# A change to a kernel

A Trainium2 kernel in Tile for eight cores. Each change is traced through the code before it is run; then its result is given, and at the end why.

## The inputs

From the reference program:

~~~python
kernel_name = 'mk_adj_preln_d1_adj_r2_b501fa'
_drawn_inputs = setup_float32
def setup_float32(seed: int=0):
    np.random.seed(seed)
    _w = jnp.asarray
    def _rec_inputs():
        import jax
        import jax.numpy as jnp
        _gk = jax.random.key(0)
        x = 7.22e-05 + 1 * jax.random.normal(jax.random.fold_in(_gk, 1), (4096, 512), jnp.float32)
        _w = (1.0 + jnp.arange(4096, dtype=jnp.float32)) ** (-0.5)
        _w = _w / _w.mean()
        _pij = jnp.clip(0.000488281 * _w[:, None] * _w[None, :], 0.0, 1.0)
        _a = jax.random.uniform(jax.random.fold_in(_gk, 2), (4096, 4096)) < _pij
        _af = _a.astype(jnp.float32)
        adj = _af
        return (x, adj)
    x, adj = _rec_inputs()
    def _L0_gnn_setup():
        import jax, jax.numpy as jnp
        import numpy as np
        N = 4096
        D = 512
        key = jax.random.key(0)
        ks = jax.random.split(key, 13)
        w_scale = 1.0 / np.sqrt(D)
        inp = {'query': jax.random.normal(ks[0], (N, D), dtype=jnp.float32), 'key': jax.random.normal(ks[1], (N, D), dtype=jnp.float32), 'value': jax.random.normal(ks[2], (N, D), dtype=jnp.float32), 'adj_matrix': jax.random.randint(ks[3], (N, N), 0, 2).astype(jnp.float32), 'Wq': jax.random.normal(ks[4], (D, D), dtype=jnp.float32) * w_scale, 'bq': jax.random.normal(ks[5], (D,), dtype=jnp.float32) * 0.01, 'Wk': jax.random.normal(ks[6], (D, D), dtype=jnp.float32) * w_scale, 'bk': jax.random.normal(ks[7], (D,), dtype=jnp.float32) * 0.01, 'Wv': jax.random.normal(ks[8], (D, D), dtype=jnp.float32) * w_scale, 'bv': jax.random.normal(ks[9], (D,), dtype=jnp.float32) * 0.01, 'Wm': jax.random.normal(ks[10], (D, D), dtype=jnp.float32) * w_scale, 'bm': jax.random.normal(ks[11], (D,), dtype=jnp.float32) * 0.01}
        return inp
    _L0_gnn_all = _L0_gnn_setup()
    _L0_gnn_in = {k: v for k, v in _L0_gnn_all.items() if k in ('key', 'value', 'Wq', 'bq', 'Wk', 'bk', 'Wv', 'bv', 'Wm', 'bm')}
    del _L0_gnn_all
    return {'x': x, 'adj': adj, 'L0_gnn_key': _L0_gnn_in['key'], 'L0_gnn_value': _L0_gnn_in['value'], 'L0_gnn_Wq': _L0_gnn_in['Wq'], 'L0_gnn_bq': _L0_gnn_in['bq'], 'L0_gnn_Wk': _L0_gnn_in['Wk'], 'L0_gnn_bk': _L0_gnn_in['bk'], 'L0_gnn_Wv': _L0_gnn_in['Wv'], 'L0_gnn_bv': _L0_gnn_in['bv'], 'L0_gnn_Wm': _L0_gnn_in['Wm'], 'L0_gnn_bm': _L0_gnn_in['bm']}
def setup_float32(seed=0):
    import zlib
    import numpy as np
    out = dict(_drawn_inputs(seed))
    spreads = {}
    factors = {'L0_gnn_bq': 62.074, 'L0_gnn_bk': 64.0, 'L0_gnn_bv': 7.201, 'L0_gnn_bm': 6.729}
    for name, (base, spread) in spreads.items():
        noise = np.random.default_rng([zlib.crc32(name.encode()), seed]).standard_normal(out[name].shape)
        drawn = base * np.exp(spread * noise) if base else spread * noise
        out[name] = jnp.asarray(drawn.astype(out[name].dtype))
    for name, factor in factors.items():
        out[name] = (out[name] * factor).astype(out[name].dtype)
    return out
def setup_inputs():
    return {k: jnp.asarray(v).astype(jnp.bfloat16) for k, v in setup_float32(0).items()}
~~~

## The kernel

This version passes the check below.

~~~python
from contextlib import ExitStack
import numpy as np
from concourse import mybir, bass
from concourse.masks import make_identity
BF = mybir.dt.bfloat16
F32 = mybir.dt.float32
I32 = mybir.dt.int32
ALU = mybir.AluOpType
ACT = mybir.ActivationFunctionType
AX = mybir.AxisListType
ENG = mybir.EngineType
N = 4096
D = 512
NT = 4
SC = 2e5 / 64.0
BIT30 = 0x40000000
BIGBITS = int(np.float32(2e14).view(np.int32))
GROUPS = [list(range(8))]
def input_shard_spec():
    ax = ("core_a", "core_b", "hbm")
    row = (ax, None)
    return {"x": row, "adj": row, "L0_gnn_key": row, "L0_gnn_value": row, "L0_gnn_Wm": row, "L0_gnn_bm": (ax,)}
def kernel(tc, ins, outs):
    nc = tc.nc
    x, adj, key, value = ins["x"], ins["adj"], ins["L0_gnn_key"], ins["L0_gnn_value"]
    Wq, Wk, Wv, Wm = (ins["L0_gnn_W" + c] for c in "qkvm")
    bq, bk, bv, bm = (ins["L0_gnn_b" + c] for c in "qkvm")
    out = outs[0]
    out_v = out[:, :].rearrange("(r t p) o -> t p r o", r=8, t=NT, p=128)
    with ExitStack() as es:
        pool = lambda name, bufs: es.enter_context(tc.sbuf_pool(name=name, bufs=bufs))
        ppool = lambda name, bufs: es.enter_context(tc.psum_pool(name=name, bufs=bufs))
        cst = pool("cst", 1)
        wp = pool("wp", 1)
        adjp = pool("adjp", 3)
        ttp = pool("ttp", 6)
        mkp = pool("mkp", 2)
        pp = pool("pp", 4)
        ptp = pool("ptp", 4)
        sm = pool("sm", 4)
        yp = pool("yp", 2)
        rcv = pool("rcv", 2)
        ps_s = ppool("ps_s", 2)
        ps_t = ppool("ps_t", 2)
        ps_y = ppool("ps_y", 2)
        def ctile(shape, dt, name):
            return cst.tile(shape, dt, name=name)
        wq = wp.tile([128, 4, D], BF, name="wq", tag="w0")
        wk = wp.tile([128, 4, D], BF, name="wk", tag="w1")
        wm = ctile([64, D], BF, "wm")
        xt = ctile([128, NT, D], BF, "xt")
        kin = wp.tile([128, 4, D], BF, name="kin", tag="w2")
        bqs = ctile([128, 4], BF, "bqs")
        bks = ctile([128, 4], BF, "bks")
        bvs = ctile([128, 4], BF, "bvs")
        bms = ctile([1, 64], BF, "bms")
        ident = ctile([128, 128], BF, "ident")
        ones = ctile([1, 128], BF, "ones")
        mhalf = ctile([128, NT], F32, "mhalf")
        adjt = {}
        for t in range(NT):
            adjt[t] = None
        def load_adj(t, eng):
            adjt[t] = adjp.tile([128, N], BF, name="adjt", tag="adjt")
            eng.dma_start(out=adjt[t][:], in_=adj[t * 128:(t + 1) * 128, :])
        kp = [ctile([128, 8, D], BF, "kp%d" % u) for u in range(4)]
        vp = [ctile([128, 8, D], BF, "vp%d" % u) for u in range(4)]
        bal = ctile([128, 8, 256], BF, "bal")
        cal = ctile([128, 8, 64], BF, "cal")
        A = ctile([128, 4, D], BF, "A")
        kpay = [ctile([128, D], BF, "kpay%d" % u) for u in range(4)]
        vpay = [ctile([128, D], BF, "vpay%d" % u) for u in range(4)]
        bpay = ctile([128, 256], BF, "bpay")
        cpay = ctile([128, 64], BF, "cpay")
        w4 = lambda w: w[:, :].rearrange("(p ob) i -> p ob i", ob=4)
        b4 = lambda b: b[:].rearrange("(p ob) -> p ob", ob=4)
        r4 = lambda a: a[:, :].rearrange("(t p) d -> p t d", p=128)
        with tc.manual_schedule(engines={ENG.PE, ENG.SP, ENG.Pool, ENG.Activation, ENG.DVE}):
            wv = wp.tile([128, 4, D], BF, name="wv", tag="w3")
            sl2 = lambda a: slice(2 * a, 2 * a + 2)
            nc.sync.dma_start(out=wq[:, 0, :], in_=w4(Wq)[:, 0, :])
            nc.scalar.dma_start(out=wk[:, 0, :], in_=w4(Wk)[:, 0, :])
            nc.sync.dma_start(out=wq[:, 1, :], in_=w4(Wq)[:, 1, :])
            nc.scalar.dma_start(out=wk[:, 1, :], in_=w4(Wk)[:, 1, :])
            nc.sync.dma_start(out=xt[:, sl2(0), :], in_=r4(x)[:, sl2(0), :])
            nc.scalar.dma_start(out=bqs[:], in_=b4(bq))
            nc.sync.dma_start(out=wq[:, 2, :], in_=w4(Wq)[:, 2, :])
            nc.scalar.dma_start(out=wk[:, 2, :], in_=w4(Wk)[:, 2, :])
            nc.sync.dma_start(out=wq[:, 3, :], in_=w4(Wq)[:, 3, :])
            nc.scalar.dma_start(out=wk[:, 3, :], in_=w4(Wk)[:, 3, :])
            nc.sync.dma_start(out=kin[:], in_=r4(key))
            nc.scalar.dma_start(out=bks[:], in_=b4(bk))
            nc.sync.dma_start(out=xt[:, sl2(1), :], in_=r4(x)[:, sl2(1), :])
            nc.sync.dma_start(out=wv[:], in_=w4(Wv))
            nc.sync.dma_start(out=wm[:], in_=Wm[:, :])
            tab = ctile([128, 1], F32, "tab")
            nc.vector.memset(tab[:], 0.0)
            nc.scalar.activation(out=tab[:], in_=tab[:], func=ACT.Exp)
            hot = vpay[3]
            nc.vector.memset(hot[:], 0.0)
            nc.vector.memset(ones[:], 1.0)
            nc.vector.memset(mhalf[:], -0.5)
            def warm(n):
                ps = ps_s.tile([128, D], F32, name="pswarm", tag="pss")
                for i in range(n):
                    nc.tensor.matmul(ps[:], lhsT=hot[:, 0:128], rhs=hot[:], start=True, stop=True)
            st = ctile([128, NT, 6], F32, "st")
            mv = ctile([128, NT, 2], F32, "mv")
            rstd = ctile([128, NT], F32, "rstd")
            ve = ctile([128, NT], F32, "ve")
            h = vpay
            hT = ctile([128, 4, NT * 128], BF, "hT")
            def ln_stats(t0):
                for t in (t0, t0 + 1):
                    nc.vector.bn_stats(out=st[:, t, :], in_=xt[:, t, :])
                for t in (t0, t0 + 1):
                    nc.vector.bn_aggr(out=mv[:, t, :], in_=st[:, t, :])
                sl = slice(t0, t0 + 2)
                nc.vector.tensor_scalar(out=ve[:, sl], in0=mv[:, sl, 1], scalar1=1e-5, scalar2=None, op0=ALU.add)
                nc.gpsimd.tensor_tensor(out=rstd[:, sl], in0=ve[:, sl], in1=mhalf[:, sl], op=ALU.pow)
            def ln_h(t0):
                for t in (t0, t0 + 1):
                    nc.vector.tensor_scalar(out=h[t][:], in0=xt[:, t, :], scalar1=mv[:, t, 0:1], scalar2=rstd[:, t:t + 1], op0=ALU.subtract, op1=ALU.mult)
            qT = ctile([128, 4, NT * 128], BF, "qT")
            qbs = ctile([128, 4], F32, "qbs")
            cc_ = ctile([128, 4], BF, "cc_")
            s_sb = ctile([128, NT], F32, "s_sb")
            c_sb = ctile([128, 1], F32, "c_sb")
            wmT = ctile([128, 4, 64], BF, "wmT")
            vcopy = nc.vector.tensor_copy
            acopy = nc.scalar.copy
            psA = {}
            def a_ob(ob):
                for ib in range(4):
                    if ob == 0:
                        pl, tg = (ps_t, "pst") if ib < 2 else (ps_y, "psy")
                        psA[ib] = pl.tile([128, D], F32, name="psA", tag=tg)
                    nc.tensor.matmul(psA[ib][:], lhsT=wq[:, ob, ib * 128:(ib + 1) * 128], rhs=wk[:, ob, :], start=ob == 0, stop=ob == 3)
                    if ob == 3:
                        acopy(out=A[:, ib, :], in_=psA[ib][:])
            def key_T(u, evac, pl=ps_s, tg="pss"):
                ps = pl.tile([128, 4, 128], BF, name="psk", tag=tg)
                for jb in range(4):
                    nc.tensor.transpose(ps[:, jb, :], kin[:, u, jb * 128:(jb + 1) * 128], ident[:])
                evac(out=kpay[u][:].rearrange("p (a b) -> p a b", a=4), in_=ps[:])
            def h_T(t):
                ps = ps_t.tile([128, 4, 128], BF, name="psh", tag="pst")
                for ib in range(4):
                    nc.tensor.transpose(ps[:, ib, :], h[t][:, ib * 128:(ib + 1) * 128], ident[:])
                nc.vector.tensor_scalar(out=hT[:, :, t * 128:(t + 1) * 128], in0=ps[:], scalar1=0.0, scalar2=None, op0=ALU.max)
            def small_cols():
                pc = ps_y.tile([128, 9], F32, name="pc", tag="psy")
                for g, (w, b) in enumerate(((wk, bqs), (wq, bks))):
                    for ib in range(4):
                        for ob in range(4):
                            nc.tensor.matmul(pc[:, g * 4 + ib:g * 4 + ib + 1], lhsT=w[:, ob, ib * 128:(ib + 1) * 128], rhs=b[:, ob:ob + 1], start=ob == 0, stop=ob == 3)
                for ob in range(4):
                    nc.tensor.matmul(pc[:, 8:9], lhsT=bqs[:, ob:ob + 1].to_broadcast([128, 128]), rhs=bks[:, ob:ob + 1], start=ob == 0, stop=ob == 3)
                nc.scalar.mul(out=qbs[:], in_=pc[:, 0:4], mul=SC)
                acopy(out=cc_[:], in_=pc[:, 4:8])
                acopy(out=c_sb[:], in_=pc[:, 8:9])
            def q_T(n0, n1):
                for jb in range(4):
                    pl, tg = (ps_t, "pst") if jb % 2 else (ps_y, "psy")
                    ps = pl.tile([128, n1 - n0], F32, name="psq", tag=tg)
                    for ib in range(4):
                        nc.tensor.matmul(ps[:], lhsT=A[:, ib, jb * 128:(jb + 1) * 128], rhs=hT[:, ib, n0:n1], start=ib == 0, stop=ib == 3)
                    nc.scalar.activation(out=qT[:, jb, n0:n1], in_=ps[:], func=ACT.Identity, bias=qbs[:, jb:jb + 1], scale=SC)
            def s_cols():
                psn = ps_y.tile([128, NT], F32, name="psn", tag="psy")
                for t in range(NT):
                    for ib in range(4):
                        nc.tensor.matmul(psn[:, t:t + 1], lhsT=hT[:, ib, t * 128:(t + 1) * 128], rhs=cc_[:, ib:ib + 1], start=ib == 0, stop=ib == 3)
                nc.vector.tensor_scalar(out=s_sb[:], in0=psn[:], scalar1=c_sb[:], scalar2=SC, op0=ALU.add, op1=ALU.mult)
            def b_slice_T():
                ps = ps_s.tile([128, 4, 64], BF, name="psw", tag="pss")
                for eb in range(4):
                    nc.tensor.transpose(ps[:, eb, :], wm[:].rearrange("p (e f) -> p f e", f=4)[:, eb, :], ident[0:64, 0:64])
                acopy(out=wmT[:], in_=ps[:])
            def b_slice():
                psb = ps_s.tile([128, 4, 64], F32, name="psB", tag="pss")
                for db in range(4):
                    for eb in range(4):
                        nc.tensor.matmul(psb[:, db, :], lhsT=wv[:, eb, db * 128:(db + 1) * 128], rhs=wmT[:, eb, :], start=eb == 0, stop=eb == 3)
                pcr = ps_y.tile([128, 64], F32, name="pcr", tag="psy")
                for eb in range(4):
                    nc.tensor.matmul(pcr[:], lhsT=bvs[:, eb:eb + 1].to_broadcast([128, 128]), rhs=wmT[:, eb, :], start=eb == 0, stop=False)
                nc.tensor.matmul(pcr[:], lhsT=ones[:], rhs=bms[:], start=False, stop=True)
                acopy(out=bpay[:].rearrange("p (a b) -> p a b", a=4), in_=psb[:])
                acopy(out=cpay[:], in_=pcr[:])
            def val_T(mb):
                pl, tg = (ps_t, "pst") if mb < 2 else (ps_y, "psy")
                ps = pl.tile([128, 4, 128], BF, name="psv", tag=tg)
                for db in range(4):
                    nc.tensor.transpose(ps[:, db, :], vin[:, mb, db * 128:(db + 1) * 128], ident[:])
                acopy(out=valT[:, :, mb * 128:(mb + 1) * 128], in_=ps[:])
            vps = {}
            def v_mm(mb, dbs):
                if 0 in dbs:
                    vps[mb] = ps_t.tile([128, 8, 64], F32, name="psV", tag="pst")
                for db in dbs:
                    nc.tensor.matmul(vps[mb][:], lhsT=valT[:, db, mb * 128:(mb + 1) * 128], rhs=bal[:, :, db * 64:(db + 1) * 64], start=db == 0, stop=db == 3)
                if 3 in dbs:
                    acopy(out=vpay[mb][:].rearrange("p (a b) -> p a b", a=8), in_=vps[mb][:])
            def v_block(mb):
                v_mm(mb, range(4))
            tts, mxs, nms, prs, rss, ypss, pts = {}, {}, {}, {}, {}, {}, {}
            mks = {}
            def S(t, u, fin=True):
                ps = ps_s.tile([128, 1024], F32, name="pss", tag="pss")
                for hf in range(2):
                    for jb in range(4):
                        nc.tensor.matmul(ps[:, hf * 512:(hf + 1) * 512], lhsT=qT[:, jb, t * 128:(t + 1) * 128], rhs=kp[u][:, hf * 4:hf * 4 + 4, jb * 128:(jb + 1) * 128], start=jb == 0, stop=jb == 3)
                tts[t, u] = ttp.tile([128, 1024], F32, name="tt", tag="tt")
                if u == 0:
                    mxs[t] = sm.tile([128, 4], F32, name="mx", tag="mx")
                av = adjt[t][:].rearrange("p (r u c) -> p r u c", r=8, u=4)[:, :, u, :]
                nc.vector.scalar_tensor_tensor(out=tts[t, u][:].rearrange("p (r c) -> p r c", r=8), in0=ps[:].rearrange("p (r c) -> p r c", r=8), scalar=s_sb[:, t:t + 1], in1=av, op0=ALU.add, op1=ALU.mult)
                if fin:
                    S_bit(t, u)
                    S_red(t, u)
            def S_bit(t, u):
                mks[t, u] = mkp.tile([128, 1024], F32, name="mk", tag="mk")
                nc.vector.tensor_scalar(out=mks[t, u][:].bitcast(I32), in0=tts[t, u][:].bitcast(I32), scalar1=BIT30, scalar2=BIGBITS, op0=ALU.bitwise_and, op1=ALU.bitwise_xor)
            def S_red(t, u):
                tt = tts[t, u]
                nc.vector.tensor_tensor_reduce(out=tt[:], in0=tt[:], in1=mks[t, u][:], scale=0.5e-5, scalar=-3.0e38, op0=ALU.subtract, op1=ALU.max, accum_out=mxs[t][:, u:u + 1])
                if u == 3:
                    nms[t] = sm.tile([128, 1], F32, name="nm", tag="nm")
                    nc.vector.tensor_reduce(out=nms[t][:], in_=mxs[t][:], axis=AX.X, op=ALU.max, negate=True)
                    rss[t] = sm.tile([128, 4], F32, name="rs", tag="rs")
            def E(t, w):
                p = pp.tile([128, 1024], BF, name="p", tag="p")
                prs[t, w] = p
                nc.scalar.activation(out=p[:], in_=tts[t, w][:], func=ACT.Exp, bias=nms[t][:], scale=1.0, accum_out=rss[t][:, w:w + 1])
            def T(t, u, evac=None):
                ps = ps_t.tile([128, 8, 128], BF, name="psp", tag="pst")
                for b in range(8):
                    nc.tensor.transpose(ps[:, b, :], prs[t, u][:, b * 128:(b + 1) * 128], ident[:])
                pt = ptp.tile([128, 8, 128], BF, name="pt", tag="pt")
                pts[t, u] = pt
                (evac or acopy)(out=pt[:], in_=ps[:])
            def PV(t, u, c0=0, c1=D):
                if u == 0:
                    ypss[t, c0] = ps_y.tile([128, c1 - c0], F32, name="yps", tag="psy")
                for b in range(8):
                    nc.tensor.matmul(ypss[t, c0][:], lhsT=pts[t, u][:, b, :], rhs=vp[u][:, b, c0:c1], start=u == 0 and b == 0, stop=u == 3 and b == 7)
            def recip(t):
                ssum = sm.tile([128, 1], F32, name="ssum", tag="ssum")
                nc.vector.reduce_sum(out=ssum[:], in_=rss[t][:], axis=AX.X)
                r = sm.tile([128, 1], F32, name="r", tag="r")
                nc.vector.reciprocal(out=r[:], in_=ssum[:])
                return r
            def F(t):
                r = recip(t)
                mine = yp.tile([128, D], BF, name="mine", tag="mine")
                nc.vector.scalar_tensor_tensor(out=mine[:], in0=ypss[t, 0][:], scalar=r[:], in1=xc[t // 2][:, t % 2, :], op0=ALU.mult, op1=ALU.add)
                every = rcv.tile([128, 8, D], BF, name="every", tag="every")
                with tc.collective(replica_groups=GROUPS, shared_outs=[every[:]], sems=1) as cc:
                    (recv,) = cc.sems
                    cc.remote_dma_broadcast_einops(every[:], mine[:], remote_sem=recv, repeat="R p f -> S p R f")
                    cc.wait_inc(recv, 16, acquire=[every[:]])
                nc.sync.dma_start(out=out_v[t], in_=every[:])
            with tc.collective(replica_groups=GROUPS, shared_outs=[k[:] for k in kp + vp] + [bal[:], cal[:]], sems=10) as cc:
                make_identity(nc, ident[:])
                nc.gpsimd.dma_start(out=bvs[:], in_=b4(bv))
                nc.gpsimd.dma_start(out=bms[:], in_=bm[:].rearrange("(a o) -> a o", a=1))
                def send(dst, src, i):
                    cc.remote_dma_broadcast_einops(dst[:], src[:], remote_sem=cc.sems[i], repeat="R p f -> S p R f")
                    cc.wait_inc(cc.sems[i], 16, acquire=[dst[:]])
                warm(5)
                a_ob(0)
                a_ob(1)
                ln_stats(0)
                ln_h(0)
                a_ob(2)
                a_ob(3)
                h_T(0)
                key_T(0, vcopy)
                h_T(1)
                key_T(1, acopy)
                small_cols()
                send(kp[0], kpay[0], 0)
                vin = wp.tile([128, 4, D], BF, name="vin", tag="w1")
                nc.sync.dma_start(out=vin[:], in_=r4(value))
                load_adj(0, nc.sync)
                ln_stats(2)
                ln_h(2)
                q_T(0, 256)
                b_slice_T()
                h_T(2)
                h_T(3)
                key_T(2, acopy)
                b_slice()
                q_T(256, 512)
                s_cols()
                send(bal, bpay, 4)
                send(kp[1], kpay[1], 1)
                send(kp[2], kpay[2], 2)
                valT = wp.tile([128, 4, D], BF, name="valT", tag="w0")
                def V(u):
                    v_block(u)
                    send(vp[u], vpay[u], 5 + u)
                S(0, 0)
                for u in range(4):
                    val_T(u)
                v_block(0)
                key_T(3, acopy, ps_y, "psy")
                send(kp[3], kpay[3], 3)
                load_adj(1, nc.gpsimd)
                send(vp[0], vpay[0], 5)
                v_mm(1, (0, 1))
                S(0, 1)
                v_mm(1, (2, 3))
                send(vp[1], vpay[1], 6)
                load_adj(2, nc.gpsimd)
                S(0, 2)
                V(2)
                V(3)
                S(0, 3)
                S(1, 0)
                send(cal, cpay, 9)
            xc = []
            for g in range(2):
                xc.append(wp.tile([128, 2, D], F32, name="xc", tag="w%d" % (2 + g)))
            for t in range(NT):
                nc.gpsimd.tensor_tensor(out=xc[t // 2][:, t % 2, :].rearrange("p (r o) -> p r o", r=8), in0=xt[:, t, :].rearrange("p (r o) -> p r o", r=8), in1=cal[:], op=ALU.add)
            E(0, 0)
            E(0, 1)
            S(1, 1)
            T(0, 0)
            E(0, 2)
            load_adj(3, nc.sync)
            S(1, 2)
            T(0, 1)
            E(0, 3)
            PV(0, 0)
            S(1, 3)
            T(0, 2)
            PV(0, 1)
            S(2, 0)
            T(0, 3)
            E(1, 0)
            PV(0, 2)
            S(2, 1)
            E(1, 1)
            PV(0, 3)
            F(0)
            T(1, 0)
            E(1, 2)
            S(2, 2)
            T(1, 1)
            E(1, 3)
            PV(1, 0)
            S(2, 3)
            T(1, 2)
            PV(1, 1)
            S(3, 0)
            T(1, 3)
            E(2, 0)
            PV(1, 2)
            S(3, 1)
            E(2, 1)
            PV(1, 3)
            F(1)
            T(2, 0)
            E(2, 2)
            S(3, 2)
            T(2, 1)
            E(2, 3)
            PV(2, 0)
            S(3, 3)
            T(2, 2)
            PV(2, 1)
            T(2, 3)
            E(3, 0)
            PV(2, 2)
            T(3, 0, vcopy)
            E(3, 1)
            PV(2, 3)
            E(3, 2)
            E(3, 3)
            F(2)
            every = rcv.tile([128, 8 * D], BF, name="every", tag="every")
            cuts = [(0, 256), (256, 384), (384, 512)]
            ev = [every[:, 2048 * (a // 256):2048 * (a // 256) + 2048].rearrange("p (r f) -> p r f", r=8)[:, :, a % 256:(b - 1) % 256 + 1] for a, b in cuts]
            with tc.collective(replica_groups=GROUPS, shared_outs=[every[:]], sems=3) as cc:
                T(3, 1, vcopy)
                PV(3, 0, 0, 256)
                T(3, 2, vcopy)
                PV(3, 1, 0, 256)
                T(3, 3, vcopy)
                PV(3, 2, 0, 256)
                PV(3, 3, 0, 256)
                r = recip(3)
                mine = yp.tile([128, D], BF, name="mine", tag="mine")
                for c, (c0, c1) in enumerate(cuts):
                    if c:
                        for u in range(4):
                            PV(3, u, c0, c1)
                    nc.vector.scalar_tensor_tensor(out=mine[:, c0:c1], in0=ypss[3, c0][:], scalar=r[:], in1=xc[1][:, 1, c0:c1], op0=ALU.mult, op1=ALU.add)
                    cc.remote_dma_broadcast_einops(ev[c], mine[:, c0:c1], remote_sem=cc.sems[c], repeat="R p f -> S p R f")
                    cc.wait_inc(cc.sems[c], 16, acquire=[ev[c]])
                    if c == 0:
                        nc.sync.dma_start(out=out_v[3][:, :, 0:256], in_=ev[0])
                nc.sync.dma_start(out=out_v[3][:, :, 256:512], in_=every[:, 2048:4096].rearrange("p (r f) -> p r f", r=8))
~~~

## The check

Each version is built for the chip and then run in the instruction-level simulator with its race detector on. The run must end, and the outputs must be finite and agree with the reference within bounds. A version can fail by a data race, a semaphore race, a deadlock, NaN or inf, wrong values, a read of memory that it has not written, or a refusal by the build. The simulator fills memory that was never written with NaN and refuses most reads of bytes that still belong to an earlier tile. Tile gives a tile its slot at its first write; tiles of one tag take their slots in the order in which the code first writes them, while other ready work may be reordered; a deadlock over slots is found when the kernel is built.

## Change 1, to the kernel above

~~~diff
--- before.py
+++ after.py
@@ -19,7 +19,7 @@
 def input_shard_spec():
     ax = ("core_a", "core_b", "hbm")
     row = (ax, None)
-    return {"x": row, "adj": row, "L0_gnn_key": row, "L0_gnn_value": row, "L0_gnn_Wm": row, "L0_gnn_bm": (ax,)}
+    return {"x": row, "adj": row, "L0_gnn_key": row, "L0_gnn_value": row, "L0_gnn_Wm": row, "L0_gnn_bm": (ax,), "L0_gnn_Wk": (None, ax)}
 def kernel(tc, ins, outs):
     nc = tc.nc
     x, adj, key, value = ins["x"], ins["adj"], ins["L0_gnn_key"], ins["L0_gnn_value"]
@@ -46,7 +46,7 @@
         def ctile(shape, dt, name):
             return cst.tile(shape, dt, name=name)
         wq = wp.tile([128, 4, D], BF, name="wq", tag="w0")
-        wk = wp.tile([128, 4, D], BF, name="wk", tag="w1")
+        wks = ctile([128, 4, 64], BF, "wks")
         wm = ctile([64, D], BF, "wm")
         xt = ctile([128, NT, D], BF, "xt")
         kin = wp.tile([128, 4, D], BF, name="kin", tag="w2")
@@ -67,7 +67,8 @@
         vp = [ctile([128, 8, D], BF, "vp%d" % u) for u in range(4)]
         bal = ctile([128, 8, 256], BF, "bal")
         cal = ctile([128, 8, 64], BF, "cal")
-        A = ctile([128, 4, D], BF, "A")
+        agl = ctile([128, 8, 258], BF, "agl")
+        apay = ctile([128, 258], BF, "apay")
         kpay = [ctile([128, D], BF, "kpay%d" % u) for u in range(4)]
         vpay = [ctile([128, D], BF, "vpay%d" % u) for u in range(4)]
         bpay = ctile([128, 256], BF, "bpay")
@@ -79,20 +80,15 @@
             wv = wp.tile([128, 4, D], BF, name="wv", tag="w3")
             sl2 = lambda a: slice(2 * a, 2 * a + 2)
             nc.sync.dma_start(out=wq[:, 0, :], in_=w4(Wq)[:, 0, :])
-            nc.scalar.dma_start(out=wk[:, 0, :], in_=w4(Wk)[:, 0, :])
+            nc.scalar.dma_start(out=wks[:], in_=w4(Wk))
             nc.sync.dma_start(out=wq[:, 1, :], in_=w4(Wq)[:, 1, :])
-            nc.scalar.dma_start(out=wk[:, 1, :], in_=w4(Wk)[:, 1, :])
+            nc.scalar.dma_start(out=wq[:, 2, :], in_=w4(Wq)[:, 2, :])
+            nc.sync.dma_start(out=wq[:, 3, :], in_=w4(Wq)[:, 3, :])
+            nc.scalar.dma_start(out=bqs[:], in_=b4(bq))
             nc.sync.dma_start(out=xt[:, sl2(0), :], in_=r4(x)[:, sl2(0), :])
-            nc.scalar.dma_start(out=bqs[:], in_=b4(bq))
-            nc.sync.dma_start(out=wq[:, 2, :], in_=w4(Wq)[:, 2, :])
-            nc.scalar.dma_start(out=wk[:, 2, :], in_=w4(Wk)[:, 2, :])
-            nc.sync.dma_start(out=wq[:, 3, :], in_=w4(Wq)[:, 3, :])
-            nc.scalar.dma_start(out=wk[:, 3, :], in_=w4(Wk)[:, 3, :])
             nc.sync.dma_start(out=kin[:], in_=r4(key))
             nc.scalar.dma_start(out=bks[:], in_=b4(bk))
             nc.sync.dma_start(out=xt[:, sl2(1), :], in_=r4(x)[:, sl2(1), :])
-            nc.sync.dma_start(out=wv[:], in_=w4(Wv))
-            nc.sync.dma_start(out=wm[:], in_=Wm[:, :])
             tab = ctile([128, 1], F32, "tab")
             nc.vector.memset(tab[:], 0.0)
             nc.scalar.activation(out=tab[:], in_=tab[:], func=ACT.Exp)
@@ -134,10 +130,15 @@
                 for ib in range(4):
                     if ob == 0:
                         pl, tg = (ps_t, "pst") if ib < 2 else (ps_y, "psy")
-                        psA[ib] = pl.tile([128, D], F32, name="psA", tag=tg)
-                    nc.tensor.matmul(psA[ib][:], lhsT=wq[:, ob, ib * 128:(ib + 1) * 128], rhs=wk[:, ob, :], start=ob == 0, stop=ob == 3)
+                        psA[ib] = pl.tile([128, 64], F32, name="psA", tag=tg)
+                    nc.tensor.matmul(psA[ib][:], lhsT=wq[:, ob, ib * 128:(ib + 1) * 128], rhs=wks[:, ob, :], start=ob == 0, stop=ob == 3)
                     if ob == 3:
-                        acopy(out=A[:, ib, :], in_=psA[ib][:])
+                        (acopy if ib % 2 else vcopy)(out=apay[:, ib * 64:(ib + 1) * 64], in_=psA[ib][:])
+            def a_bias():
+                ps = ps_s.tile([128, 1], F32, name="psab", tag="pss")
+                for ob in range(4):
+                    nc.tensor.matmul(ps[:], lhsT=wks[:, ob:ob + 1, :].to_broadcast([128, 2, 64]), rhs=bqs[:, ob:ob + 1], start=ob == 0, stop=ob == 3)
+                acopy(out=apay[:, 256:258], in_=ps[:].to_broadcast([128, 2]))
             def key_T(u, evac, pl=ps_s, tg="pss"):
                 ps = pl.tile([128, 4, 128], BF, name="psk", tag=tg)
                 for jb in range(4):
@@ -149,22 +150,24 @@
                     nc.tensor.transpose(ps[:, ib, :], h[t][:, ib * 128:(ib + 1) * 128], ident[:])
                 nc.vector.tensor_scalar(out=hT[:, :, t * 128:(t + 1) * 128], in0=ps[:], scalar1=0.0, scalar2=None, op0=ALU.max)
             def small_cols():
-                pc = ps_y.tile([128, 9], F32, name="pc", tag="psy")
-                for g, (w, b) in enumerate(((wk, bqs), (wq, bks))):
-                    for ib in range(4):
-                        for ob in range(4):
-                            nc.tensor.matmul(pc[:, g * 4 + ib:g * 4 + ib + 1], lhsT=w[:, ob, ib * 128:(ib + 1) * 128], rhs=b[:, ob:ob + 1], start=ob == 0, stop=ob == 3)
+                pc = ps_y.tile([128, 5], F32, name="pc", tag="psy")
+                for ib in range(4):
+                    for ob in range(4):
+                        nc.tensor.matmul(pc[:, ib:ib + 1], lhsT=wq[:, ob, ib * 128:(ib + 1) * 128], rhs=bks[:, ob:ob + 1], start=ob == 0, stop=ob == 3)
                 for ob in range(4):
-                    nc.tensor.matmul(pc[:, 8:9], lhsT=bqs[:, ob:ob + 1].to_broadcast([128, 128]), rhs=bks[:, ob:ob + 1], start=ob == 0, stop=ob == 3)
-                nc.scalar.mul(out=qbs[:], in_=pc[:, 0:4], mul=SC)
-                acopy(out=cc_[:], in_=pc[:, 4:8])
-                acopy(out=c_sb[:], in_=pc[:, 8:9])
+                    nc.tensor.matmul(pc[:, 4:5], lhsT=bqs[:, ob:ob + 1].to_broadcast([128, 128]), rhs=bks[:, ob:ob + 1], start=ob == 0, stop=ob == 3)
+                acopy(out=cc_[:], in_=pc[:, 0:4])
+                acopy(out=c_sb[:], in_=pc[:, 4:5])
+            def q_bias():
+                av = agl[:].rearrange("p (b two) c -> p b two c", two=2)
+                for z in range(2):
+                    nc.scalar.mul(out=qbs[64 * z:64 * z + 64, :], in_=av[64 * z:64 * z + 64, :, z, 256], mul=SC)
             def q_T(n0, n1):
                 for jb in range(4):
                     pl, tg = (ps_t, "pst") if jb % 2 else (ps_y, "psy")
                     ps = pl.tile([128, n1 - n0], F32, name="psq", tag=tg)
                     for ib in range(4):
-                        nc.tensor.matmul(ps[:], lhsT=A[:, ib, jb * 128:(jb + 1) * 128], rhs=hT[:, ib, n0:n1], start=ib == 0, stop=ib == 3)
+                        nc.tensor.matmul(ps[:], lhsT=agl[:, 2 * jb:2 * jb + 2, ib * 64:(ib + 1) * 64], rhs=hT[:, ib, n0:n1], start=ib == 0, stop=ib == 3)
                     nc.scalar.activation(out=qT[:, jb, n0:n1], in_=ps[:], func=ACT.Identity, bias=qbs[:, jb:jb + 1], scale=SC)
             def s_cols():
                 psn = ps_y.tile([128, NT], F32, name="psn", tag="psy")
@@ -261,32 +264,37 @@
                     cc.remote_dma_broadcast_einops(every[:], mine[:], remote_sem=recv, repeat="R p f -> S p R f")
                     cc.wait_inc(recv, 16, acquire=[every[:]])
                 nc.sync.dma_start(out=out_v[t], in_=every[:])
-            with tc.collective(replica_groups=GROUPS, shared_outs=[k[:] for k in kp + vp] + [bal[:], cal[:]], sems=10) as cc:
+            with tc.collective(replica_groups=GROUPS, shared_outs=[k[:] for k in kp + vp] + [bal[:], cal[:], agl[:]], sems=11) as cc:
                 make_identity(nc, ident[:])
                 nc.gpsimd.dma_start(out=bvs[:], in_=b4(bv))
                 nc.gpsimd.dma_start(out=bms[:], in_=bm[:].rearrange("(a o) -> a o", a=1))
                 def send(dst, src, i):
                     cc.remote_dma_broadcast_einops(dst[:], src[:], remote_sem=cc.sems[i], repeat="R p f -> S p R f")
                     cc.wait_inc(cc.sems[i], 16, acquire=[dst[:]])
+                vin = wp.tile([128, 4, D], BF, name="vin", tag="w1")
                 warm(5)
                 a_ob(0)
                 a_ob(1)
-                ln_stats(0)
-                ln_h(0)
                 a_ob(2)
                 a_ob(3)
+                a_bias()
+                send(agl, apay, 10)
+                ln_stats(0)
+                nc.gpsimd.dma_start(out=wv[:], in_=w4(Wv))
+                nc.gpsimd.dma_start(out=wm[:], in_=Wm[:, :])
+                ln_h(0)
+                small_cols()
+                key_T(0, acopy)
+                key_T(1, acopy)
+                send(kp[0], kpay[0], 0)
+                ln_stats(2)
+                load_adj(0, nc.gpsimd)
                 h_T(0)
-                key_T(0, vcopy)
                 h_T(1)
-                key_T(1, acopy)
-                small_cols()
-                send(kp[0], kpay[0], 0)
-                vin = wp.tile([128, 4, D], BF, name="vin", tag="w1")
-                nc.sync.dma_start(out=vin[:], in_=r4(value))
-                load_adj(0, nc.sync)
-                ln_stats(2)
                 ln_h(2)
+                q_bias()
                 q_T(0, 256)
+                nc.gpsimd.dma_start(out=vin[:], in_=r4(value))
                 b_slice_T()
                 h_T(2)
                 h_T(3)
@@ -298,27 +306,26 @@
                 send(kp[1], kpay[1], 1)
                 send(kp[2], kpay[2], 2)
                 valT = wp.tile([128, 4, D], BF, name="valT", tag="w0")
-                def V(u):
-                    v_block(u)
-                    send(vp[u], vpay[u], 5 + u)
                 S(0, 0)
                 for u in range(4):
                     val_T(u)
+                key_T(3, acopy)
+                load_adj(1, nc.gpsimd)
+                send(kp[3], kpay[3], 3)
                 v_block(0)
-                key_T(3, acopy, ps_y, "psy")
-                send(kp[3], kpay[3], 3)
-                load_adj(1, nc.gpsimd)
                 send(vp[0], vpay[0], 5)
-                v_mm(1, (0, 1))
+                v_block(1)
                 S(0, 1)
-                v_mm(1, (2, 3))
                 send(vp[1], vpay[1], 6)
                 load_adj(2, nc.gpsimd)
+                v_block(2)
                 S(0, 2)
-                V(2)
-                V(3)
+                send(vp[2], vpay[2], 7)
+                v_block(3)
+                S(1, 0)
+                send(vp[3], vpay[3], 8)
+                S(1, 1)
                 S(0, 3)
-                S(1, 0)
                 send(cal, cpay, 9)
             xc = []
             for g in range(2):
@@ -327,7 +334,6 @@
                 nc.gpsimd.tensor_tensor(out=xc[t // 2][:, t % 2, :].rearrange("p (r o) -> p r o", r=8), in0=xt[:, t, :].rearrange("p (r o) -> p r o", r=8), in1=cal[:], op=ALU.add)
             E(0, 0)
             E(0, 1)
-            S(1, 1)
             T(0, 0)
             E(0, 2)
             load_adj(3, nc.sync)
~~~

### Trace

1. Hunks in order.
- Spec: `"L0_gnn_Wk": (None, ax)`, so each core holds 64 columns of Wk.
- Tiles: `wk` (tag w1) goes and `wks` [128,4,64] comes. `A` goes, and `agl` [128,8,258] and `apay` [128,258] come.
- Loads: `wks`, the `wq` quarters and `bqs` are redistributed over two queues. `wv` and `wm` leave SP.
- `a_ob`: psA is 64 wide and is copied into `apay`. `a_bias` is new and uses tag pss.
- `small_cols`: 5 columns. `q_bias` is new. `q_T` takes its lhsT from `agl`.
- Collective: `agl` joins the shared outputs and sems becomes 11. Sends, loads and pools are reordered. `vin` is alone in w1.
- Tail: `key_T(3)` goes back to pss, `V` goes, the S order changes, and the later `S(1, 1)` is removed.

2. Is the slice of Wk laid out like Wq? `w4(Wk)` maps row 4p+ob to (p, ob), over a local [512,64] array, and gives [128,4,64], the shape of `wks`. `wq` uses the same split, so each matmul pairs equal rows. For core r, psA[ib][i, c] is the product for row ib*128+i and column 64r+c. All four ob steps accumulate, start at 0 and stop at 3, in four separate banks (two pst, two psy). The new width changes no bank.

3. Does `q_T` reassemble A? `apay[:, ib * 64:(ib + 1) * 64]` becomes `agl[:, r, ib*64 ...]`. For jb=0 the lhsT takes r=0,1 and gives columns 0..127; for jb=2 it takes r=4,5, columns 256..383; for jb=3, r=6,7, columns 384..511. The free shape [2,64] has 128 stationary columns and K is 128. The step of 258 elements stays inside the partition row, the element start is 2-byte aligned, and the output is at most 256 fp32 wide. The indices are right.

4. Does the bias land in the right partition? The lhsT in `a_bias` is `wks[:, ob:ob+1, :].to_broadcast([128, 2, 64])`, so PSUM row p holds the sum for column 64r + p mod 64. The copy fills columns 256 and 257, so all 258 columns of `apay` are written: 0..255 by the four psA copies and two here. In `q_bias`, z=0, jb=1 reads agl[0:64, 2, 256], columns 128..191; z=1, jb=3 reads agl[64:128, 7, 256], columns 448..511. Those are jb*128+64z+c, as `qbs[:, jb:jb + 1]` needs. Each ScalarE mul keeps the same 64 partitions for input and output. Both z halves write all of qbs before `q_T(0, 256)`.

5. Is the bf16 bias too coarse? Earlier it went from PSUM to fp32 qbs; now it passes through bf16 `apay`. Relative error is at most about 2^-9. The sum of bias and product is rounded to bf16 `qT` anyway, and A itself is bf16. The extra error is of the size of one already present, though systematic over rows. This is a small risk and no plain failure.

6. Who writes `agl` before it is read? Only `send(agl, apay, 10)`, whose wait is `cc.wait_inc(cc.sems[i], 16, acquire=[dst[:]])`. Index 10 is inside sems=11, and no other send uses it: 0–3 kp, 4 bal, 5–8 vp, 9 cal. `agl` is in the shared outputs, so the collective covers the peers' writes as it covers bal. q_bias and q_T come after the send in code. How the helper splits 516-byte rows is not printed; 516 is a multiple of 4.

7. Are the stale names gone? `wk` was read in a_ob and small_cols, both rewritten. `A` was read in q_T, rewritten. `V` has no remaining call. `small_cols` now gives cc_ from columns 0..3 and c_sb from 4, and both are written by matmuls. `vin` is declared before use; its bytes come from `nc.gpsimd.dma_start(out=vin[:], in_=r4(value))` ahead of `val_T`. `wv` and `wm` are loaded by Pool ahead of b_slice_T and b_slice.

8. Can the per-engine orders form a cycle? Pool issues the agl send, which needs PE, ACT and DVE copies that need only wq, wks, bqs. It then issues wv and wm, while the pow of ln_stats(0) comes before them and waits only on DVE's `ve`. DVE does the psA copies, stats, then ln_h(0), which waits for that pow. Next Pool sends kp[0], which needs key_T(0) on ACT; PE reaches it after small_cols, not after h_T. The second pow follows, and then ln_h(2) after the h_T evacuations. Every wait points backward in code. Should Pool block in wait_inc, all cores have issued their send before it.

9. Do tag slots close? w0: wq is last read in small_cols, before valT's first write. w2: kin is last read in key_T(3), before xc[0]. w3: wv is last read in b_slice, before xc[1]. PSUM: a_bias takes a pss slot after warm; key_T(3) takes one between S(0,0) and S(0,1), and its copy on ACT follows directly. vps takes pst and is evacuated by ACT within each v_block. Pools remain 4+2+2 = 8 banks.

10. The tt pool has 6 slots. First writes are (0,0), (0,1), (0,2), (1,0), (1,1), (0,3): exactly six before any E. The seventh, S(1,2), follows E(0,0). Even with strict rotation, the tenth, S(2,1), wants (1,0), and E(1,0) precedes it; the eleventh, S(2,2), wants (1,1), and E(1,1) precedes it; the last, S(3,3), wants (2,1), after E(2,1). `nms[0]` is made in S(0,3), before E(0,0), when all four `mx` columns of t=0 exist.

11. adjt has 3 slots: 0, 1, 2 load before S(2,0). S(1,0) and S(1,1) read adjt[1], loaded by `load_adj(1, nc.gpsimd)`. `load_adj(3, nc.sync)` needs adjt[0] free; its last reader, S(0,3), is earlier. vpay doubles as h and hot: vpay[3] is rewritten by ln_h(2) after warm, and by v_block(3) after h_T(3).

12. Space in bytes per partition. Before: w tags 16384; kp and vp 65536; bal and cal 5120; A 4096; payloads 8192+640; hT and qT 8192; wm, xt, wmT 5632; ident, ones, bms 640; small constants padded to 32 about 500; adjp 24576; ttp 24576; mkp 8192; pp and ptp 16384; sm 640; yp 2048; rcv 16384. The sum is about 207,700. The change adds 512 + 4128 + 516 − 4096 = 1060, about 1,100 with padding: 208,800. The Trainium skill's SBUF page leaves about 208 KiB, 212,992, so it fits by about 4 KB.

13. Operand legality: ScalarE and VectorE read PSUM and write SBUF in the new copies; Pool touches no PSUM. The zero-step PSUM read and weight read repeat elements in sources only. psA's two evacuating engines work on different banks, and apay's columns are disjoint.

14. Weighing: no certain fault was met. The riskiest new access is the read of `agl` by q_bias and q_T, closed by `acquire=[dst[:]]` after sem 10 reaches 16. What remains is the 3-D lhsT and the 516-byte send under unseen builder rules, then the coarser bias. The forecast is that the version passes.

Verdict before the run: it passes the check (chance of passing: 86 in 100).

### Result

The version was refused by the build.

~~~text
AssertionError: matmul: the stationary operand (lhsT) lowers to [[256, 128], [0, 2], [1, 64]], which must be a [K, M] pattern with exactly one free dimension (got 3 dims including the partition dim); slice or rearrange lhsT so its free dims merge (the compiler back end: "RHS AP can only have one free dimension")
~~~

## Trying a fix

The message refuses a stationary operand lowered to [[256, 128], [0, 2], [1, 64]]. These numbers are `wks[:, ob:ob + 1, :].to_broadcast([128, 2, 64])` in the added `a_bias`: a `wks` row has 4*64 = 256 elements, the repeat has step 0, and 64 columns follow. Steps 0 and 1 cannot merge, so two free dimensions remain where one is allowed. The rewritten `q_T` repeats the slip: `agl[:, 2 * jb:2 * jb + 2, ...]` has free pairs [258, 2] and [1, 64], and 258 is not 64. Both operands need 128 contiguous columns. Local copies supply them while the Wk slice and the broadcast remain. The `mk` slots hold 4096 bytes each and are idle until `S(0, 0)`, so both copies fit there without more SBUF.

~~~diff
--- before.py
+++ after.py
@@ -136,7 +136,10 @@
                         (acopy if ib % 2 else vcopy)(out=apay[:, ib * 64:(ib + 1) * 64], in_=psA[ib][:])
             def a_bias():
+                wk2 = mkp.tile([128, 4, 128], BF, name="wk2", tag="mk")
+                for z in range(2):
+                    vcopy(out=wk2[:, :, z * 64:(z + 1) * 64], in_=wks[:])
                 ps = ps_s.tile([128, 1], F32, name="psab", tag="pss")
                 for ob in range(4):
-                    nc.tensor.matmul(ps[:], lhsT=wks[:, ob:ob + 1, :].to_broadcast([128, 2, 64]), rhs=bqs[:, ob:ob + 1], start=ob == 0, stop=ob == 3)
+                    nc.tensor.matmul(ps[:], lhsT=wk2[:, ob, :], rhs=bqs[:, ob:ob + 1], start=ob == 0, stop=ob == 3)
                 acopy(out=apay[:, 256:258], in_=ps[:].to_broadcast([128, 2]))
             def key_T(u, evac, pl=ps_s, tg="pss"):
@@ -168,5 +171,5 @@
                     ps = pl.tile([128, n1 - n0], F32, name="psq", tag=tg)
                     for ib in range(4):
-                        nc.tensor.matmul(ps[:], lhsT=agl[:, 2 * jb:2 * jb + 2, ib * 64:(ib + 1) * 64], rhs=hT[:, ib, n0:n1], start=ib == 0, stop=ib == 3)
+                        nc.tensor.matmul(ps[:], lhsT=A[:, ib, jb * 128:(jb + 1) * 128], rhs=hT[:, ib, n0:n1], start=ib == 0, stop=ib == 3)
                     nc.scalar.activation(out=qT[:, jb, n0:n1], in_=ps[:], func=ACT.Identity, bias=qbs[:, jb:jb + 1], scale=SC)
             def s_cols():
@@ -294,4 +297,7 @@
                 ln_h(2)
                 q_bias()
+                A = mkp.tile([128, 4, D], BF, name="A", tag="mk")
+                for ib in range(4):
+                    (acopy if ib % 2 else vcopy)(out=A[:, ib, :].rearrange("p (r c) -> p r c", r=8), in_=agl[:, :, ib * 64:(ib + 1) * 64])
                 q_T(0, 256)
                 nc.gpsimd.dma_start(out=vin[:], in_=r4(value))
~~~

Both refused shapes become a [K, M] pattern with 128 unit-step columns. `wk2` takes 1024 bytes and `A` 4096 bytes of the two `mk` slots, so the space total is unchanged. Their last reads, in `a_bias` and `q_T(256, 512)`, precede the first two masks, so no slot cycle forms. What remains is the send of 258-element rows, the tight SBUF total and the bf16 bias, all hidden until now by the build refusal. Chance of passing: 77 in 100.

The patched version passed the check.

The pass confirms that the two copied operands satisfy the operand rule, and that the 516-byte rows, the SBUF total and the bf16 bias hold in the check; the patched version was not run on a chip. No run tested the `q_T` hunk alone. The patch cures the fault for the check. It gives up reading `agl` directly in the `q_T` matmuls: six local copies are added, and the first two masks now wait for the `mk` slots to be freed. One sentence of the try is too strong: "Both operands need 128 contiguous columns." The message asks for one free dimension, not for a step of 1. The try's "Both refused shapes" also says too much: the message prints only the operand of `a_bias`, and that of `q_T` is judged by the same rule.

## Why change 1 failed

The rule comes from the build's message: a stationary operand is a [K, M] pattern "with exactly one free dimension". It limits the shape of the access pattern, not the number of columns or the values that they pick. Before the change every `lhsT` kept it: `wk[:, ob, ib * 128:(ib + 1) * 128]` and `A[:, ib, jb * 128:(jb + 1) * 128]` are single runs within one row, and `bqs[:, ob:ob + 1].to_broadcast([128, 128])` is one repeated element.

On a chip. The build refuses this version, so no program exists and nothing reaches a chip.

The trace in hindsight. Step 3 went wrong: "The free shape [2,64] has 128 stationary columns and K is 128" counted elements, not dimensions, and closed on right indices. Step 4 quoted the refused operand and checked only where the values land. Step 13 passed the "weight read" because it repeats a source, without asking whether one free dimension remains. Step 14 did name "the 3-D lhsT" as a remaining risk, then left it to unseen builder rules and forecast a pass.

Recounting the space sum in step 12 and the slot order in step 10 changes neither. Step 5 gives too small a bound: bf16 keeps 8 significant bits, so rounding costs up to 2^-8 of a value, not 2^-9. Its conclusion stands, for the patched version still sends the bias as bf16 in `apay` and passes.

To carry over. When a change feeds `lhsT` from a gathered or broadcast buffer, write out its [step, count] pairs and check that the free dimensions merge into one. Two dimensions of nonzero step merge when the outer step is the inner count times the inner step. In `agl` that would take 64 × 1 = 64, and the outer step is 258; rows of 256 would not merge either. A copy that places the 64-column blocks side by side does merge.
